# A change to a kernel

A Trainium2 kernel in raw Bass. Each change is traced through the code before it is run; then its result is given, and at the end why.

## The kernel

This version passes the check below. Parts that the changes do not touch are left out, as marked.

~~~python
from contextlib import ExitStack
import concourse.bass as bass
from concourse import mybir
P = 128
NBATCH, SEQ, D = 8, 256, 256
T = NBATCH * SEQ
NT = T // P
BLK = 512
NB = T // BLK
KD = D // P
H, HD = 16, 16
GH = P // HD
F = 1024
NF = F // P
E0, E1 = 9, 4
NLEAF, LEAFW, DEPTH, TREES = 16, 64, 4, 3
# ... lines 17 to 19 left out
BIG = 1.0e30
ALU = mybir.AluOpType
ACT = mybir.ActivationFunctionType
AXX = mybir.AxisListType.X
# ... lines 24 to 28 left out
ds = bass.ds
# ... lines 30 to 34 left out
    ROWS[_name] = (sum(n for _, n in ROWS.values()), _n)
NCOLS = sum(n for _, n in COLS.values())
# ... lines 37 to 52 stand in the diff
T_CHOSEN, T_PLACED, T_STEPS = 12, 35, 38
def wait(eng, sem, value):
    if not isinstance(value, int) or value > 0:
        eng.wait_ge(sem, value)
def decoder_kernel(nc, a, out):
    ctx = ExitStack()
    with ctx:
# ... lines 60 to 68 left out
        def psem(name):
            phase_sems.append(nc.alloc_semaphore(name=name))
            return phase_sems[-1]
# ... lines 72 to 76 left out
        xnT = sb("xnT", [P, KD, T])
        ctxT = sb("ctxT", [P, KD, T])
        wbuf = sb("wbuf", [P, 3, 4096])
        hbuf = sb("hbuf", [P, 4096])
        vbuf = sb("vbuf", [P, 4096])
# ... lines 82 to 90 left out
        xs = sb("xs", [P, 2, D])
        ts = sb("ts", [P, 2, D])
# ... lines 93 to 108 left out
        ident = sb("ident", [P, P])
# ... lines 110 to 114 left out
        rank = sb("rank", [P, E0 - 1])
        logit = sb("logit", [P, NT, E0 - 1])
        rt = sb("rt", [P, 3, NT, E0 - 1])
# ... lines 118 to 120 left out
        step_exp = sb("step_exp", [P, TREES * TSTEPS], I32)
# ... lines 122 to 129 left out
        ps = ctx.enter_context(nc.psum_tensor("ps", [P, 8, 512], F32))
# ... lines 131 to 134 left out
        w1 = [wbuf[:, s, 0:2048].rearrange("p (k f) -> p k f", k=KD) for s in range(3)]
        w2 = [wbuf[:, s, 2048:4096].rearrange("p (f d) -> p f d", f=NF) for s in range(3)]
# ... lines 137 to 170 left out
        class Norm:
            LINKS = 7
            def __init__(self, name, per, w=2):
                self.per, self.w = per, w
                self.link = psem(name + "_link")
                self.rstd = psem(name + "_rstd")
                self.centred = psem(name + "_centred")
# ... lines 178 to 229 left out
        def transpose_pair(pe, bank, src):
            for k in range(KD):
                for t in range(2):
                    ins = pe.transpose(ps[:, bank, k * SEQ + t * P:k * SEQ + (t + 1) * P], src[:, t, k * P:(k + 1) * P], ident[:, :])
            return ins
# ... lines 235 to 237 left out
        def phase_setup():
            cst = psem("cst")
# ... lines 240 to 245 left out
            xs4 = hbuf[:, 3072:4096].rearrange("p (t d) -> p t d", t=4)
            ctx_rows = a["ctx"].rearrange("(t p) d -> p t d", p=P)
            with nc.Block() as block:
# ... lines 249 to 266 left out
                def _(pool):
# ... lines 268 to 279 left out
                    zeros = rt[:, 0, :, :].rearrange("p a b -> p (a b)")
# ... lines 281 to 312 left out
                def _(pe):
                    pe.wait_ge(cst, 4)
                    with pe.Fori(0, NB) as blk:
                        for u in range(2):
                            pe.wait_ge(nrm.link, nrm.done(blk, 0))
                            wait(pe, kept[2 * u], blk)
                            transpose_pair(pe, 2 * u, xs4[:, 2 * u:2 * u + 2, :]).then_inc(turned, 1)
                            pe.wait_ge(ctx_in[u], blk * 16 + 16)
                            wait(pe, kept[2 * u + 1], blk)
                            transpose_pair(pe, 2 * u + 1, prob[:, u].rearrange("p a b s -> p (a b) s")).then_inc(turned, 1)
        def phase_heads(l, sync_tail):
# ... lines 324 to 346 left out
            link = psem(n + "link")
# ... lines 348 to 350 left out
            kmb = [hbuf[:, i * 2048:(i + 1) * 2048].rearrange("p (e g s) -> p e g s", e=2, g=KD) for i in range(2)]
            va = [vbuf[:, i * 1024:(i + 1) * 1024].rearrange("p (t h c) -> p t h c", t=2, h=H) for i in range(2)]
            PT = wbuf[:, 1:3, :].rearrange("p a (b h s) -> p (a b) h s", h=2, s=SEQ)
# ... lines 354 to 361 stand in the diff
                b, rest = divmod(unit - AT[kind], UNITS)
                if rest or not 0 <= b < NBATCH or (kind in ("K0", "K1", "Q0", "Q1") and b % 2):
# ... lines 364 to 398 left out
            with nc.Block() as block:
# ... lines 400 to 403 left out
                def _(pool):
# ... lines 405 to 425 left out
                    def below_diagonal(b, k):
                        g, kt, p = st_tile(k)
# ... lines 428 to 459 left out
                def _(act):
                    def keep_keys(b, m):
# ... lines 462 to 465 left out
                        bias = col("L0_bk", m) if l == 0 else 0.0
                        act.activation(kT[:, m, :], ps[:, a_bank(f"K{m}", b), :], ACT.Identity, bias=bias).then_inc(a_free, 1)
                    def keep_queries(b, m):
                        blk = b // 2
                        act.wait_ge(a_full, a_no[f"Q{m}", b] + 1)
                        bias = col("L0_bq", m) if l == 0 else 0.0
# ... lines 472 to 782 left out
            h_full = psem(n + "h_full")
            h_in = psem(n + "h_in")
# ... lines 785 to 789 left out
            g_full = psem(n + "g_full")
            g_in = psem(n + "g_in")
# ... lines 792 to 799 left out
            link = psem(n + "link")
            tabled = psem(n + "tabled")
            expw = psem(n + "expw")
            cst = psem(n + "cst")
            sent = psem(n + "sent")
# ... lines 805 to 810 left out
            t_full = psem(n + "t_full")
# ... lines 812 to 824 left out
            second = nc.alloc_sbuf_tensor_at(f"{n}second", [P, n_exp, NF * D], F32, offset=places["wbuf"] + 2 * 4 * 4096)
# ... lines 826 to 829 left out
            def hidden(f):
                return ps[:, f % 4, 0:FINE]
# ... lines 832 to 834 left out
            def ring(eng, step):
                for s in range(2 * FIRST):
                    step(s, s % 2, s // 2, False)
                with eng.Fori(FIRST, pairs) as i:
                    for v in range(2):
                        step(i * 2 + v, v, i, False)
                step(steps - 1, 0, pairs, True)
# ... lines 842 to 856 left out
                    def step(ins):
                        count[0] += 1
                        ins.then_inc(link, 1)
                        dve.wait_ge(link, count[0])
# ... lines 861 to 981 left out
                    def ring_step(s, v, k, last):
                        dve.wait_ge(y_full[v], k + 1)
                        dve.wait_ge(y_st[v], k * 16)
                        dve.wait_ge(ld_b[v], k * 32 + 32)
                        dve.tensor_tensor(y_sb[v], ps[:, 4 + v, 0:D], b2_sb[:, v, :], ALU.add).then_inc(y_out[v], 1)
# ... lines 987 to 1117 left out
                    def rows_in(s):
                        act.wait_ge(g_full, s + 1)
                        act.activation(xgT, ps[:, 6, 0:KD * FINE].rearrange("p (k t) -> p k t", k=KD), ACT.Identity).then_inc(g_in, 1)
                    def ring_step(s, v, k, last):
                        act.wait_ge(ld_b[v], k * 32 + 32)
                        for f in range(NF):
                            act.wait_ge(h_full, (s + lead) * NF + (f + 1))
                            act.activation(hs[:, f, :], hidden(f), func, bias=b1_sb[:, v, f:f + 1]).then_inc(h_in, 1)
                        if not last:
                            rows_in(s + 1)
# ... lines 1128 to 1213 left out
                    def rows_T(v, k):
                        pe.wait_ge(ld_g[v], k * 16 + 16)
                        for kk in range(KD):
                            ins = pe.transpose(ps[:, 6, kk * FINE:(kk + 1) * FINE], xg_sb[v][:, kk * P:(kk + 1) * P], ident[:, :])
                        ins.then_inc(g_full, 1)
# ... lines 1219 to 1282 left out
            h_full = psem(n + "h_full")
            h_in = psem(n + "h_in")
# ... lines 1285 to 1287 left out
            g_full = psem(n + "g_full")
            g_in = psem(n + "g_in")
# ... lines 1290 to 1297 left out
            link = psem(n + "link")
            tabled = psem(n + "tabled")
            cst = psem(n + "cst")
            sent = psem(n + "sent")
# ... lines 1302 to 1306 left out
            t_full = psem(n + "t_full")
# ... lines 1308 to 1323 left out
            def hidden(f):
                return ps[:, f % 4, 0:FINE]
# ... lines 1326 to 1328 left out
            def ring(eng, step):
                for s in range(2 * FIRST):
                    step(s, s % 2, s // 2, False)
                with eng.Fori(FIRST, pairs) as i:
                    for v in range(2):
                        step(i * 2 + v, v, i, False)
                step(steps - 1, 0, pairs, True)
# ... lines 1336 to 1350 left out
                    def step(ins):
                        count[0] += 1
                        ins.then_inc(link, 1)
                        dve.wait_ge(link, count[0])
# ... lines 1355 to 1441 left out
                    def ring_step(s, v, k, last):
                        dve.wait_ge(y_full[v], k + 1)
                        dve.wait_ge(y_st[v], k * 16)
                        dve.wait_ge(ld_b[v], k * 32 + 32)
                        dve.tensor_tensor(y_sb[v], ps[:, 4 + v, 0:D], b2_sb[:, v, :], ALU.add).then_inc(y_out[v], 1)
# ... lines 1447 to 1547 left out
                    def rows_in(s):
                        act.wait_ge(g_full, s + 1)
                        act.activation(xgT, ps[:, 6, 0:KD * FINE].rearrange("p (k t) -> p k t", k=KD), ACT.Identity).then_inc(g_in, 1)
                    def ring_step(s, v, k, last):
                        act.wait_ge(ld_b[v], k * 32 + 32)
                        for f in range(NF):
                            act.wait_ge(h_full, s * NF + (f + 1))
                            act.activation(hs[:, f, :], hidden(f), func, bias=b1_sb[:, v, f:f + 1]).then_inc(h_in, 1)
                        if not last:
                            rows_in(s + 1)
# ... lines 1558 to 1618 left out
                    def rows_T(v, k):
                        pe.wait_ge(ld_g[v], k * 16 + 16)
                        for kk in range(KD):
                            ins = pe.transpose(ps[:, 6, kk * FINE:(kk + 1) * FINE], xg_sb[v][:, kk * P:(kk + 1) * P], ident[:, :])
                        ins.then_inc(g_full, 1)
# ... lines 1624 to 1795 left out
        class Single:
            def __init__(self, n):
                self.s_full = psem(n + "s_full")
                self.maxed = psem(n + "maxed")
                self.e_in = psem(n + "e_in")
                self.p_full = psem(n + "p_full")
                self.p_in = psem(n + "p_in")
# ... lines 1803 to 1817 left out
            def exps(self, act, blk, from_psum):
                for u in range(2):
                    for qt in range(2):
# ... lines 1821 to 1823 left out
                        act.activation(dst, src, ACT.Exp, bias=negmax[:, u, qt, 0:1], accum_out=rowsum[:, u, qt, 0:1]).then_inc(self.e_in, 1)
            def turned(self, act, blk):
                for u in range(2):
                    act.wait_ge(self.p_full, blk * 2 + (u + 1))
                    act.activation(probT[:, u].rearrange("p a b -> p (a b)"), ps[:, 6 + u, :], ACT.Identity).then_inc(self.p_in, 1)
# ... lines 1829 to 1836 stand in the diff
            counted = psem(n + "counted")
            cst = psem(n + "cst")
            r_full = psem(n + "r_full")
            r_in = psem(n + "r_in")
            ld_leafm = psem(n + "ld_leafm")
# ... lines 1842 to 1857 stand in the diff
            t_in = psem(n + "t_in")
            o_full = psem(n + "o_full")
            o_in = psem(n + "o_in")
            rg = psem(n + "rg")
# ... lines 1862 to 1868 stand in the diff
                return hbuf[:, o:o + w]
            decs, chA, chB = (hb(i * LT * NLEAF, LT * NLEAF).rearrange("p (t l) -> p t l", l=NLEAF) for i in range(3))
            o = 3 * LT * NLEAF
            chosen, s1, s2, tmp = (hb(o + i * LT * NPAIR, LT * NPAIR) for i in range(4))
            o += 4 * LT * NPAIR
            pq, pn, pa, pb = (hb(o + i * PT, PT) for i in range(4))
            flags = hb(o + 4 * PT, 2 * LT).rearrange("p (t f) -> p t f", f=2)
            upper, ones = oT[:, 0, 0:P], oT[:, 0, P:2 * P]
# ... lines 1877 to 1910 stand in the diff
                    count = [0]
                    def step(ins):
# ... lines 1913 to 1918 stand in the diff
                    nb = small[:, E1:].unsqueeze(1).broadcast_to([P, NT // 2, TREES * NODES])
# ... lines 1920 to 1932 left out
                    first, second = src[:, :, 0::2], src[:, :, 1::2]
                    by_tree = lambda x, e: x.rearrange("p (t e) -> p t e", e=e)
                    step(dve.tensor_tensor(by_tree(chosen, NPAIR), first, second, ALU.add))
                    assert count[0] == T_CHOSEN, count[0]
                    step(dve.tensor_reduce(flags[:, :, 0], first, AXX, ALU.add))
# ... lines 1938 to 1945 stand in the diff
                    step(dve.tensor_copy(s1, total))
                    src, dst, sh = s1, s2, 1
                    while sh < NT:
                        dve.tensor_copy(by_tile(dst)[:, 0:sh, :], by_tile(src)[:, 0:sh, :])
                        step(dve.tensor_tensor(by_tile(dst)[:, sh:, :], by_tile(src)[:, sh:, :], by_tile(src)[:, 0:NT - sh, :], ALU.add))
                        src, dst, sh = dst, src, 2 * sh
# ... lines 1952 to 1960 stand in the diff
                        dve.tensor_copy(by_tree(dst, NPAIR)[:, :, 0:sh], by_tree(src, NPAIR)[:, :, 0:sh])
                        step(dve.tensor_tensor(by_tree(dst, NPAIR)[:, :, sh:], by_tree(src, NPAIR)[:, :, sh:], by_tree(src, NPAIR)[:, :, 0:NPAIR - sh], ALU.add))
# ... lines 1963 to 1965 left out
                    step(dve.tensor_tensor(by_tile(place), by_tile(place), pq.unsqueeze(1).broadcast_to([P, NT, PT]), ALU.add))
                    step(dve.tensor_tensor(tmp, chosen, place, ALU.mult))
# ... lines 1968 to 1996 stand in the diff
                            for qt in range(2):
                                dve.wait_ge(at.s_full, blk * 4 + (2 * u + qt + 1))
                                dve.tensor_reduce(negmax[:, u, qt, 0:1], ps[:, 2 * u + qt, 0:SEQ], AXX, ALU.max, negate=True).then_inc(at.maxed, 1)
# ... lines 2000 to 2014 left out
                        wait(dve, n_full, blk * 2)
# ... lines 2016 to 2071 stand in the diff
                    pool.wait_ge(link, T_PLACED)
                    pool.wait_ge(zeroed, 48)
                    for r in range(TREES):
                        for t in range(NT):
                            pool.indirect_dma_start(a[f"xt{r}"], bass.IndirectOffsetOnAxis(rowt[:, t * TREES + r:t * TREES + r + 1], 0),
                                                    x_row(t), None).then_inc(sent[r], 16)
# ... lines 2078 to 2117 stand in the diff
                                act.wait_ge(t_full, blk * 4 + (2 * i + u + 1))
                                act.activation(dst[:, :, u * SEQ:(u + 1) * SEQ], ps[:, 2 * i + u, :].rearrange("p (k t) -> p k t", k=KD),
                                               ACT.Identity, scale=(1.0 if i else D ** -0.5)).then_inc(t_in, 1)
# ... lines 2121 to 2126 left out
                def _(pe):
# ... lines 2128 to 2134 left out
                    for j in range(NT // 2):
                        wait(pe, r_in, max(0, j - 3))
# ... lines 2137 to 2140 left out
                        ins.then_inc(r_full, 1)
                    pe.wait_ge(link, T_CHOSEN)
# ... lines 2143 to 2187 stand in the diff
                        at.turn(pe, blk)
                        pe.wait_ge(got_v[blk], 64)
                        wait(pe, o_in, blk * 2)
                        for u in range(2):
                            pe.wait_ge(at.p_in, blk * 2 + (u + 1))
# ... lines 2193 to 2199 stand in the diff
                    norm_T(NB - 1)
        def phase_padded(sync_tail):
# ... lines 2202 to 2236 left out
            with nc.Block() as block:
                @block.sync
                def _(sp):
                    sp.dma_start(padi, a["pad"].unsqueeze(0).broadcast_to([P, T])).then_inc(ld_pad, 16)
# ... lines 2241 to 2310 left out
                def _(dve):
# ... lines 2312 to 2319 left out
                    def mask(blk):
                        for u in range(2):
                            sc = prob[:, u, :, 1, :]
                            pm, pa = (x[:, blk * BLK + u * SEQ:blk * BLK + (u + 1) * SEQ].unsqueeze(1).broadcast_to([P, 2, SEQ]) for x in (padm, pada))
                            done = (blk * 2 + u) * 2
# ... lines 2325 to 2330 left out
                    def outputs(blk):
                        for u in range(2):
                            dve.wait_ge(e_in, blk * 2 + (u + 1))
                            dve.reciprocal(rinv[:, u, :, 0], rowsum[:, u, :, 0]).then_inc(inv, 1)
                            dve.wait_ge(inv, blk * 2 + (u + 1))
                            dve.wait_ge(o_full, blk * 2 + (u + 1))
                            for t in range(2):
                                ins = dve.scalar_tensor_tensor(ts4[:, 2 * u + t, :], ps[:, 2 + u, t * D:(t + 1) * D], rinv[:, u, t, 0:1],
                                                               rowsA[:, 1, :], ALU.mult, ALU.add)
                            ins.then_inc(o_in, 1)
                        dve.wait_ge(o_in, blk * 2 + 2)
# ... lines 2342 to 2460 left out
        def phase_last():
# ... lines 2462 to 2470 left out
            h_full, h_in = psem(n + "h_full"), psem(n + "h_in")
            y_full, y_in = psem(n + "y_full"), psem(n + "y_in")
# ... lines 2473 to 2475 left out
            with nc.Block() as block:
# ... lines 2477 to 2548 left out
                def _(pe):
                    with pe.Fori(0, NB) as blk:
# ... lines 2551 to 2560 left out
                        for u in range(2):
# ... lines 2562 to 2569 left out
                            ins.then_inc(y_full, 1)
        LAST_LOAD = (0, 2)
        def during_attn0(sp):
            zero = rt[:, :, :, :].rearrange("p a b c -> p (a b c)")[:, 0:ROW]
            for r in range(TREES):
                sp.dma_start(a[f"xt{r}"].rearrange("(n p) d -> p n d", p=P),
                             zero.unsqueeze(1).broadcast_to([P, TSTEPS * SUB // P, ROW])).then_inc(zeroed, 16)
# ... lines 2577 to 2605 left out
        phase_last()
def tree_records(v):
# ... lines 2608 to 2629 stand in the diff
    from concourse.bass_utils import run_bass_kernel_spmd
    v = {k: np.asarray(x) for k, x in inputs.items()}
    def colsof(x, n):
        return x.reshape(n, P).T
    arrays = {
# ... lines 2635 to 2641 left out
        "rep": np.stack([np.tile(v[f"L1_xattn_{w}"].T, (GH, 1)) for w in ("Wq", "Wk", "Wv")], axis=1),
# ... lines 2643 to 2672 left out
    for r in range(TREES):
        a[f"xt{r}"] = nc.dram_tensor(f"tree{r}_rows", (TSTEPS * SUB, ROW), F32).ap()
        a[f"yt{r}"] = nc.dram_tensor(f"tree{r}_outputs", (TSTEPS * SUB, D), F32).ap()
    a["yg"] = nc.dram_tensor("expert_outputs", (XROWS, D), F32).ap()
# ... lines 2677 to 2679 left out
~~~

## The check

Each version is built for the chip and then run in the instruction-level simulator with its race detector on. The run must end, and the outputs must be finite and agree with the reference within bounds. A version can fail by a data race, a semaphore race, a deadlock, NaN or inf, wrong values, a read of memory that it has not written, or a refusal by the build. The simulator fills memory that was never written with NaN and refuses most reads of bytes that still belong to an earlier tile. The race detector takes semaphore waits and drains, with what follows from them, as order. Queue order serves between TensorE's matmuls and transposes, except in the row-tile case below; on another engine it does not order a compute instruction's write after an earlier compute instruction's read, whatever the distance. It also counts as data races, when nothing orders them, two engines on one PSUM bank and 32-partition quadrant, reads included; two matmuls from different row tiles of one tiling mode into one bank and quadrant; and two Pool instructions in which different Q7 cores both read or both write the same 16 partitions, the cores being counted from each operand's start partition. A wait on an engine's compute instruction covers its earlier compute instructions. Most reads of SBUF or PSUM bytes last written under another tensor's name are refused, padding included.

## Change 1, to the kernel above

~~~diff
--- before.py
+++ after.py
@@ -37,16 +37,17 @@
 NROWS = sum(n for _, n in ROWS.values())
 NSMALL = E1 + TREES * NODES
 NGATEW = (E0 - 1) + E1 + TREES * NODES
-SUB = 256
-STEPS_OF = tuple((n - e) // SUB + e for e, n in ((E0 - 1, 2 * T), (E1, T)))
+SUB = P
 FINE = P
 FINE_OF = tuple((n - e) // FINE + e for e, n in ((E0 - 1, 2 * T), (E1, T)))
 XROWS = 2 * T + max(FINE_OF) * FINE
 NPAIR = NLEAF // 2
 TSTEPS = (T - NPAIR) // SUB + NPAIR
 NFLAG = 2 * TREES
-ROW = D + NFLAG
-REC = 2 * D + 1
+NPART = 3 * NFLAG
+ROW = D + NPART
+ROUND = 6
+REC = 2 * NPAIR * D
 EXP_LINK = 13
 CHOSEN_LINK = (14, 7)
 EXPERT_LINK = (30, 22)
@@ -354,8 +355,8 @@
             avs = [prob[:, i].rearrange("p a b s -> p (a b) s") for i in range(2)]
             ctx_tok = [probT[:, i] for i in range(2)]
             UNITS, LAG = 8, 10
-            AT = {"K0": -6, "K1": -5, "Q0": -4, "Q1": -3, "NMT": 9, "V": 12, "AV0": 16, "AV1": 20,
-                  "TOK0": 22, "TOK1": 23, "BACK": 25, "WO": 27, "LNT": 32}
+            AT = {"K0": -6, "K1": -6, "Q0": -4, "Q1": -4, "NMT": 8, "V": 12, "AV0": 16, "AV1": 20,
+                  "TOK0": 22, "TOK1": 22, "BACK": 24, "WO": 26, "LNT": 32}
             LAST = (NBATCH - 1) * UNITS + AT["LNT"]
             units = range(AT["K0"], LAST + 1)
             def due(kind, unit):
@@ -1829,8 +1830,6 @@
         vtok = rowsF[:, 4:8, :]
         def phase_trees(sync_tail):
             n = "L2f_"
-            SLOTS = 3
-            PER = TSTEPS // SLOTS
             TOTAL = TREES * TSTEPS
             nodes = psem(n + "nodes")
             link = psem(n + "link")
@@ -1842,16 +1841,18 @@
             blank = psem(n + "blank")
             leafm_in = psem(n + "leafm_in")
             sent = [psem(n + f"sent{r}") for r in range(TREES)]
-            ld_g = [psem(n + f"ld_g{v}") for v in range(SLOTS)]
-            ld_r = [psem(n + f"ld_r{v}") for v in range(SLOTS)]
+            ld_w2 = [psem(n + f"ld_tree{r}") for r in range(TREES)]
+            ld_b2 = psem(n + "ld_b2")
+            part = psem(n + "part")
+            placed = psem(n + "placed")
+            ld_g = [psem(n + f"ld_g{v}") for v in range(ROUND)]
             g_full = psem(n + "g_full")
-            g_in = psem(n + "g_in")
-            f_in = psem(n + "f_in")
+            x_in = psem(n + "x_in")
             h_full = psem(n + "h_full")
             h_in = psem(n + "h_in")
-            y_full = [psem(n + f"y_full{v}") for v in range(SLOTS)]
-            y_out = [psem(n + f"y_out{v}") for v in range(SLOTS)]
-            y_st = [psem(n + f"y_st{v}") for v in range(SLOTS)]
+            y_full = psem(n + "y_full")
+            y_out = psem(n + "y_out")
+            y_st = [psem(n + f"y_st{v}") for v in range(ROUND)]
             got = [psem(n + f"got{r}") for r in range(2)]
             got_v = [psem(n + f"got_v{blk}") for blk in range(NB)]
             t_full = psem(n + "t_full")
@@ -1862,7 +1863,7 @@
             n_full = psem(n + "n_full")
             xT_in = psem(n + "xT_in")
             nrm = Norm(n + "norm", 1, 4)
-            xs4 = hbuf[:, 0:1024].rearrange("p (t d) -> p t d", t=4)
+            xs4 = wbuf[:, 0, 0:1024].rearrange("p (t d) -> p t d", t=4)
             at = Single(n)
             LT, PT = TREES * NT, NPAIR * TREES
             def hb(o, w):
@@ -1877,34 +1878,61 @@
             stepno = dec[:, :, :, :].rearrange("p a b c -> p (a b c)")[:, 0:TSTEPS]
             stage_flat = stage[:, :, :].rearrange("p k t -> p (k t)")
             def x_row(i):
-                return vbuf[:, i * ROW:(i + 1) * ROW] if i < NT - 1 else stage_flat[:, 0:ROW]
-            leafm_room = stage_flat[:, ROW:ROW + TREES * P // 2]
-            leafm = leafm_room.bitcast(BF16).rearrange("p (r c) -> p r c", r=TREES)
-            leafm_ld = rt[0:NFLAG, :, :, :].rearrange("p a b c -> p (a b c)")
+                if i < NT - 2:
+                    return vbuf[:, i * ROW:(i + 1) * ROW]
+                return stage_flat[:, (i - NT + 2) * ROW:(i - NT + 3) * ROW]
+            leafm_room = stage_flat[:, 2 * ROW:2 * ROW + P // 2]
+            leafm = leafm_room.bitcast(BF16)
+            lead = rt[0:NPART, :, :, :].rearrange("p a b c -> p (a b c)")
+            leafm_ld, own = lead[:, 0:P], lead[:, P:P + TREES]
             prob_flat = prob[:, :, :, :, :].rearrange("p a b c s -> p (a b c s)")
             probT_flat = probT[:, :, :, :].rearrange("p a b s -> p (a b s)")
             att_flat = attw[:, 0].rearrange("p w k n -> p (w k n)")
             q_flat, k_flat = (x[:, :, :].rearrange("p k t -> p (k t)") for x in (qT, kT))
-            rows = [prob_flat[:, v * 2 * ROW:(v + 1) * 2 * ROW].rearrange("p (t d) -> p t d", t=2) for v in range(SLOTS)]
-            rec = [att_flat[:, v * REC:(v + 1) * REC] for v in range(SLOTS)]
-            b2r = [q_flat[:, v * D:(v + 1) * D] for v in range(SLOTS)]
-            hid = q_flat[:, SLOTS * D:SLOTS * D + SUB]
-            xT = k_flat[:, 0:KD * SUB].rearrange("p (k t) -> p k t", k=KD)
-            flagTb_room = k_flat[:, KD * SUB:KD * SUB + SLOTS * SUB // 2]
-            flagTb = [flagTb_room[:, v * SUB // 2:(v + 1) * SUB // 2].bitcast(BF16) for v in range(SLOTS)]
-            flagT = [ts[:, 0, :], ts[:, 1, :], xs[:, 0, :]]
-            y_sb = [probT_flat[:, v * 2 * D:(v + 1) * 2 * D].rearrange("p (t d) -> p t d", t=2) for v in range(SLOTS)]
-            outs = [x.rearrange("p (t d) -> p t d", t=NT) for x in (wbuf[:, 1, :], wbuf[:, 2, :], vbuf[:, :])]
-            def ring(eng, step):
+            rows = [prob_flat[:, v * ROW:(v + 1) * ROW] for v in range(ROUND)]
+            y_sb = [probT_flat[:, v * D:(v + 1) * D] for v in range(ROUND)]
+            hid = [q_flat[:, v * SUB:(v + 1) * SUB] for v in range(3)]
+            xT = [k_flat[:, v * D:(v + 1) * D] for v in range(3)]
+            flagT_room = k_flat[:, 3 * D:3 * D + 3 * SUB // 2]
+            flagT = [flagT_room[:, v * SUB // 2:(v + 1) * SUB // 2].bitcast(BF16) for v in range(3)]
+            b2_room = att_flat[:, 0:NPAIR * D // 2]
+            b2T = b2_room.bitcast(BF16)
+            w1s = [att_flat[:, NPAIR * D // 2 + v * D:NPAIR * D // 2 + (v + 1) * D] for v in range(3)]
+            b1c = att_flat[:, NPAIR * D // 2 + 3 * D:NPAIR * D // 2 + 3 * D + TREES * NPAIR].rearrange("p (r e) -> p r e", r=TREES)
+            w1r, w2r = ([wbuf[:, r % 2, i * NPAIR * D:(i + 1) * NPAIR * D].rearrange("p (e c) -> p e c", e=NPAIR) for r in range(TREES)] for i in range(2))
+            b2x = probT_flat[0:NFLAG, 0:NPAIR * D]
+            b2_mid, b2_low = (prob_flat[0:NFLAG, i * NPAIR * D // 2:(i + 1) * NPAIR * D // 2].bitcast(BF16) for i in range(2))
+            def out_tile(r, t):
+                if r == 1:
+                    b, j = t // 4, t % 4
+                    return xnT[:, j // 2, b * BLK + (j % 2) * D:b * BLK + (j % 2 + 1) * D]
+                return (hbuf if r == 0 else vbuf)[:, t * D:(t + 1) * D]
+            def turn_outputs(pe, bank, r, t0):
+                for k in range(KD):
+                    for t in range(2):
+                        ins = pe.transpose(ps[:, bank, k * SEQ + t * P:k * SEQ + (t + 1) * P], out_tile(r, t0 + t)[:, k * P:(k + 1) * P], ident[:, :])
+                return ins
+            class Step:
+                def __init__(self, r, i, j, ahead):
+                    n = r * TSTEPS + j + ahead
+                    self.g = n + i * ROUND
+                    if isinstance(i, int):
+                        r = self.g // TSTEPS
+                    self.r, self.s = r, self.g - r * TSTEPS
+                    self.v3, self.v, self.k = n % 3, n % ROUND, i + n // ROUND
+                def expert(self, eng):
+                    return eng.value_load(step_exp[0:1, ds(self.s + self.r * TSTEPS, 1)], min_val=0, max_val=NPAIR - 1)
+            def ring(eng, step, whole=TSTEPS // ROUND):
                 for r in range(TREES):
-                    whole = PER - (r == TREES - 1)
-                    with eng.Fori(0, whole) as i:
-                        for v in range(SLOTS):
-                            step(r, i * SLOTS + (r * TSTEPS + v), v, i + r * PER, False)
-                for v in range(SLOTS):
-                    step(TREES - 1, TOTAL - SLOTS + v, v, TREES * PER - 1, v == SLOTS - 1)
-            def after(v, k):
-                return (v + 1) % SLOTS, k + (v == SLOTS - 1)
+                    first = int(r == 0)
+                    if first:
+                        for j in range(ROUND):
+                            step(lambda ahead: Step(0, 0, j, ahead))
+                    with eng.Fori(first, whole) as i:
+                        for j in range(ROUND):
+                            step(lambda ahead: Step(r, i, j, ahead))
+                    for s in range(whole * ROUND, TSTEPS):
+                        step(lambda ahead: Step(r, s // ROUND, s % ROUND, ahead))
             with nc.Block() as block:
                 @block.vector
                 def _(dve):
@@ -1913,6 +1941,11 @@
                         count[0] += 1
                         ins.then_inc(link, 1)
                         dve.wait_ge(link, count[0])
+                    dve.wait_ge(ld_b2, 16)
+                    dve.wait_ge(part, 1)
+                    dve.tensor_tensor(b2x, b2x, b2T[0:NFLAG], ALU.subtract).then_inc(part, 1)
+                    dve.wait_ge(part, 3)
+                    dve.tensor_tensor(b2x, b2x, b2_mid, ALU.subtract).then_inc(part, 1)
                     dve.wait_ge(nodes, 1)
                     raw = chB.rearrange("p t l -> p (t l)")[:, 0:LT * NODES]
                     half = NT // 2 * TREES * NODES
@@ -1938,8 +1971,10 @@
                     step(dve.tensor_reduce(flags[:, :, 1], second, AXX, ALU.add))
                     dve.wait_ge(r_in, NT // 2)
                     per_tok = flags.rearrange("p (t r) f -> p t (r f)", t=NT)
-                    step(dve.tensor_copy(vbuf[:, 0:(NT - 1) * ROW].rearrange("p (t d) -> p t d", d=ROW)[:, :, D:ROW], per_tok[:, 0:NT - 1, :]))
-                    step(dve.tensor_copy(x_row(NT - 1)[:, D:ROW], per_tok[:, NT - 1, :]))
+                    for room, first, last in ((vbuf, 0, NT - 2), (stage_flat, NT - 2, NT)):
+                        w = last - first
+                        to = room[:, 0:w * ROW].rearrange("p (t d) -> p t d", d=ROW)[:, :, D:ROW].rearrange("p t (c f) -> p t c f", c=3)
+                        step(dve.tensor_copy(to, per_tok[:, first:last, :].unsqueeze(2).broadcast_to([P, w, 3, NFLAG])))
                     dve.wait_ge(counted, 1)
                     by_tile = lambda x: x.rearrange("p (t e) -> p t e", e=PT)
                     before, total = ps[:, 6, 0:NT * PT], ps[:, 7, 0:NT * PT]
@@ -1952,9 +1987,10 @@
                     step(dve.tensor_tensor(dst, src, total, ALU.subtract))
                     step(dve.tensor_tensor(dst, dst, before, ALU.add))
                     place = dst
-                    step(dve.tensor_scalar(pq, by_tile(src)[:, NT - 1, :], 1.0 / SUB, 1.0, ALU.mult, ALU.add))
-                    below = tmp[:, 0:PT * 8].rearrange("p (e j) -> p e j", j=8)
-                    step(dve.tensor_tensor(below, pq.unsqueeze(2).broadcast_to([P, PT, 8]), rank[:, :].unsqueeze(1).broadcast_to([P, PT, 8]), ALU.is_gt))
+                    step(dve.tensor_scalar(pq, by_tile(src)[:, NT - 1, :], 1.0 / SUB, None, ALU.mult))
+                    dve.wait_ge(cst, 3)
+                    below = tmp[:, 0:PT * NT].rearrange("p (e j) -> p e j", j=NT)
+                    step(dve.tensor_tensor(below, pq.unsqueeze(2).broadcast_to([P, PT, NT]), stepno[:, 0:NT].unsqueeze(1).broadcast_to([P, PT, NT]), ALU.is_gt))
                     step(dve.tensor_reduce(pn, below, AXX, ALU.add))
                     src, dst, other, sh = pn, pa, pb, 1
                     while sh < NPAIR:
@@ -1968,29 +2004,31 @@
                     step(dve.tensor_reduce(flags[:, :, 0], by_tree(tmp, NPAIR), AXX, ALU.add))
                     step(dve.tensor_copy(rowt[:, :], flags[:, :, 0]))
                     assert count[0] == T_PLACED, count[0]
-                    dve.wait_ge(cst, 3)
-                    full = tmp[:, 0:TOTAL * NPAIR].rearrange("p (r s e) -> p r s e", r=TREES, e=NPAIR)
-                    step(dve.tensor_tensor(full, by_tree(src, NPAIR).unsqueeze(2).broadcast_to([P, TREES, TSTEPS, NPAIR]),
+                    wide = hb(0, TOTAL * NPAIR)
+                    step(dve.tensor_tensor(wide.rearrange("p (r s e) -> p r s e", r=TREES, e=NPAIR),
+                                           by_tree(src, NPAIR).unsqueeze(2).broadcast_to([P, TREES, TSTEPS, NPAIR]),
                                            stepno.unsqueeze(1).unsqueeze(3).broadcast_to([P, TREES, TSTEPS, NPAIR]), ALU.is_le))
                     pair_of = s1[:, 0:TOTAL] if place is s2 else s2[:, 0:TOTAL]
-                    step(dve.tensor_reduce(pair_of, tmp[:, 0:TOTAL * NPAIR].rearrange("p (s e) -> p s e", e=NPAIR), AXX, ALU.add))
-                    for r in range(TREES):
-                        e = slice(r * TSTEPS, (r + 1) * TSTEPS)
-                        ins = dve.tensor_scalar(step_exp[:, e], pair_of[:, e], float(NPAIR - 1), float(r * NPAIR), ALU.min, ALU.add)
-                    step(ins)
+                    step(dve.tensor_reduce(pair_of, wide.rearrange("p (s e) -> p s e", e=NPAIR), AXX, ALU.add))
+                    step(dve.tensor_scalar(step_exp[:, :], pair_of, float(NPAIR - 1), None, ALU.min))
                     assert count[0] == T_STEPS, count[0]
                     dve.wait_ge(blank, 1)
-                    def flags_in(g, v):
-                        dve.wait_ge(g_full, g + 1)
-                        dve.tensor_copy(flagT[v][0:NFLAG], ps[0:NFLAG, 7, 0:SUB])
-                        dve.tensor_copy(flagTb[v][0:NFLAG], ps[0:NFLAG, 7, 0:SUB]).then_inc(f_in, 1)
-                    def ring_step(r, g, v, k, last):
-                        if not last:
-                            flags_in(g + 1, after(v, k)[0])
-                        dve.wait_ge(y_full[v], k + 1)
-                        dve.wait_ge(y_st[v], k * 16)
-                        dve.tensor_copy(y_sb[v], ps[:, 3 + v, :].rearrange("p (t d) -> p t d", t=2)).then_inc(y_out[v], 1)
-                    flags_in(0, 0)
+                    dve.wait_ge(ld_leafm, 16)
+                    def rows_in(s):
+                        if not isinstance(s.s, int) or s.s <= 2:
+                            dve.wait_ge(ld_w2[s.r], 16)
+                        e = s.expert(dve)
+                        wait(dve, y_full, s.g - 2)
+                        dve.tensor_copy(w1s[s.v3], w1r[s.r][:, ds(e, 1), :][:, 0, :])
+                        dve.wait_ge(g_full, s.g + 1)
+                        dve.tensor_copy(xT[s.v3], ps[:, s.v3, 0:D])
+                        dve.tensor_scalar(flagT[s.v3][0:NPART], ps[0:NPART, s.v3, D:D + SUB], own[:, s.r:s.r + 1], None, ALU.mult).then_inc(x_in, 1)
+                    def ring_step(at_step):
+                        s = at_step(2)
+                        if s.r < TREES:
+                            rows_in(s)
+                    rows_in(Step(0, 0, 0, 0))
+                    rows_in(Step(0, 0, 1, 0))
                     ring(dve, ring_step)
                     for blk in range(NB):
                         for u in range(2):
@@ -2016,56 +2054,45 @@
                         nrm.result(dve, blk, 0, lambda t: xs4[:, t, :], xp)
                 @block.sync
                 def _(sp):
-                    sp.dma_start(leafm_ld, a["leafm"]).then_inc(ld_leafm, 16)
+                    sp.dma_start(lead[:, 0:P + TREES], a["leafm"]).then_inc(ld_leafm, 16)
+                    sp.dma_start(b2x, a["L2_b2r"]).then_inc(ld_b2, 16)
+                    def load_tree(r):
+                        sp.dma_start(wbuf[:, r % 2, :], a["L2_rec"][r, :, 0:REC]).then_inc(ld_w2[r], 16)
+                    load_tree(0)
+                    load_tree(1)
+                    sp.dma_start(b1c, a["L2_rec"][:, :, REC:REC + NPAIR].rearrange("r p e -> p r e")).then_inc(ld_b2, 16)
                     sync_tail(sp)
-                    def load_weights(r, s, v, k):
-                        e = sp.value_load(step_exp[0:1, ds(s + r * TSTEPS, 1)], min_val=0, max_val=TREES * NPAIR - 1)
-                        wait(sp, y_full[v], k)
-                        sp.dma_start(rec[v], a["L2_rec"][ds(e, 1)].rearrange("e p c -> (e p) c")).then_inc(ld_r[v], 16)
-                        sp.dma_start(b2r[v][0:NFLAG], a["L2_b2r"][ds(e, 1)].rearrange("e p d -> (e p) d")).then_inc(ld_r[v], 16)
-                    def load_rows_of(r, s, v):
-                        wait(sp, g_full, s + (r * TSTEPS - SLOTS + 1))
-                        sp.dma_start(rows[v], a[f"xt{r}"][ds(s * SUB, SUB)].rearrange("(t p) d -> p t d", p=P)).then_inc(ld_g[v], 16)
-                    def store(r, s, v, k):
-                        sp.wait_ge(y_out[v], k + 1)
-                        sp.dma_start(a[f"yt{r}"][ds(s * SUB, SUB)].rearrange("(t p) d -> p t d", p=P), y_sb[v]).then_inc(y_st[v], 16)
-                    def rest(r, s, v, k):
-                        if isinstance(s, int) and s < SLOTS:
-                            store(r - 1, s + TSTEPS - SLOTS, v, k - 1)
-                        else:
-                            store(r, s - SLOTS, v, k - 1)
-                        load_weights(r, s, v, k)
-                        if isinstance(s, int) and s == TSTEPS - 1:
-                            if r < TREES - 1:
-                                sp.wait_ge(sent[r + 1], NT * 16)
-                                load_rows_of(r + 1, 0, 0)
-                        else:
-                            load_rows_of(r, s + 1, (v + 1) % SLOTS)
                     sp.wait_ge(blank, 1)
-                    sp.wait_ge(link, T_STEPS)
-                    for v in range(SLOTS):
-                        load_weights(0, v, v, 0)
+                    sp.wait_ge(part, 5)
+                    for i, src in enumerate((b2_mid, b2_low)):
+                        sp.dma_start(b2T[(i + 1) * NFLAG:(i + 2) * NFLAG], src).then_inc(placed, 16)
+                    sp.wait_ge(placed, 32)
+                    def load_rows_of(s):
+                        wait(sp, g_full, s.g - (ROUND - 1))
+                        sp.dma_start(rows[s.v], a[f"xt{s.r}"][ds(s.s * SUB, SUB)]).then_inc(ld_g[s.v], 16)
+                    def store(s):
+                        sp.wait_ge(y_out, s.g + 1)
+                        sp.dma_start(a[f"yt{s.r}"][ds(s.s * SUB, SUB)], y_sb[s.v]).then_inc(y_st[s.v], 16)
+                    def ring_step(at_step):
+                        done, coming = at_step(0), at_step(8)
+                        store(done)
+                        if isinstance(done.s, int) and done.r == 0 and done.s == TSTEPS - 1:
+                            load_tree(2)
+                        if coming.r < TREES:
+                            if isinstance(coming.s, int) and coming.s == 0:
+                                sp.wait_ge(sent[coming.r], NT * 16)
+                            load_rows_of(coming)
                     sp.wait_ge(sent[0], NT * 16)
-                    for s in range(SLOTS + 1):
-                        load_rows_of(0, s, s % SLOTS)
-                    for r in range(TREES):
-                        if r:
-                            for v in range(SLOTS):
-                                rest(r, v, v, r * PER)
-                        with sp.Fori(1, PER - 1) as i:
-                            for v in range(SLOTS):
-                                rest(r, i * SLOTS + v, v, i + r * PER)
-                        for v in range(SLOTS):
-                            rest(r, TSTEPS - SLOTS + v, v, r * PER + PER - 1)
-                    for v in range(SLOTS):
-                        store(TREES - 1, TSTEPS - SLOTS + v, v, TREES * PER - 1)
+                    for s in range(8):
+                        load_rows_of(Step(0, 0, s, 0))
+                    ring(sp, ring_step, TSTEPS // ROUND - 1)
                 @block.gpsimd
                 def _(pool):
                     pool.memset(ones, 1.0).then_inc(cst, 1)
                     pool.wait_ge(cst, 1)
                     pool.affine_select(out=upper, in_=ones, pattern=[[1, P]], compare_op=ALU.is_gt, fill=0.0,
                                        base=0, channel_multiplier=-1).then_inc(cst, 1)
-                    for room in (q_flat[:, 0:SLOTS * D], flagTb_room, leafm_room, ts[:, :, :], xs[:, 0, :]):
+                    for room in (flagT_room, leafm_room, b2_room):
                         ins = pool.memset(room, 0.0)
                     ins.then_inc(blank, 1)
                     pool.iota(stepno, pattern=[[1, TSTEPS]], base=0, channel_multiplier=0, allow_small_or_imprecise_dtypes=True).then_inc(cst, 1)
@@ -2078,40 +2105,54 @@
                     for r in range(TREES):
                         pool.wait_ge(sent[r], NT * 16)
                     for r in range(TREES):
-                        for v in range(SLOTS):
-                            pool.wait_ge(y_st[v], PER * (r + 1) * 16)
+                        for v in range(ROUND):
+                            pool.wait_ge(y_st[v], len(range(v, TSTEPS * (r + 1), ROUND)) * 16)
                         for t in range(NT):
-                            pool.indirect_dma_start(outs[r][:, t, :], None, a[f"yt{r}"],
+                            pool.indirect_dma_start(out_tile(r, t), None, a[f"yt{r}"],
                                                     bass.IndirectOffsetOnAxis(rowt[:, t * TREES + r:t * TREES + r + 1], 0)).then_inc(got[r] if r < 2 else got_v[t // 4], 16)
                     for blk in range(NB):
                         nrm.power(pool, blk, 0)
                 @block.scalar
                 def _(act):
+                    act.wait_ge(blank, 1)
+                    act.wait_ge(ld_b2, 16)
+                    act.activation(b2T[0:NFLAG], b2x, ACT.Identity).then_inc(part, 1)
+                    act.wait_ge(part, 2)
+                    act.activation(b2_mid, b2x, ACT.Identity).then_inc(part, 1)
+                    act.wait_ge(part, 4)
+                    act.activation(b2_low, b2x, ACT.Identity).then_inc(part, 1)
                     for j in range(NT // 2):
                         act.wait_ge(r_full, j + 1)
                         for t in range(2):
                             ins = act.activation(x_row(2 * j + t)[:, 0:D], ps[:, j % 4, t * D:(t + 1) * D], ACT.Identity)
                         ins.then_inc(r_in, 1)
                     act.wait_ge(ld_leafm, 16)
-                    act.wait_ge(blank, 1)
-                    act.activation(leafm[0:NFLAG].rearrange("p r c -> p (r c)"), leafm_ld, ACT.Identity).then_inc(leafm_in, 1)
-                    def rows_in(g):
-                        act.wait_ge(g_full, g + 1)
-                        act.activation(xT, ps[:, 6, :].rearrange("p (k t) -> p k t", k=KD), ACT.Identity).then_inc(g_in, 1)
-                    def ring_step(r, g, v, k, last):
-                        act.wait_ge(ld_r[v], k * 32 + 32)
-                        act.wait_ge(h_full, g + 1)
-                        act.activation(hid, ps[:, v, 0:SUB], ACT.Relu, bias=rec[v][:, REC - 1:REC]).then_inc(h_in, 1)
-                        if not last:
-                            rows_in(g + 1)
+                    act.activation(leafm[0:NPART], leafm_ld, ACT.Identity).then_inc(leafm_in, 1)
+                    act.wait_ge(ld_b2, 32)
+                    act.wait_ge(link, T_STEPS)
+                    def hidden(s):
+                        e = s.expert(act)
+                        wait(act, y_full, s.g - 2)
+                        act.wait_ge(h_full, s.g + 1)
+                        act.activation(hid[s.v3], ps[:, 3 + s.v3, 0:SUB], ACT.Relu, bias=b1c[:, s.r, ds(e, 1)]).then_inc(h_in, 1)
+                    def outputs(s):
+                        act.wait_ge(y_full, s.g + 1)
+                        if not isinstance(s.k, int) or s.k:
+                            act.wait_ge(y_st[s.v], s.k * 16)
+                        act.activation(y_sb[s.v], ps[:, 3 + s.v3, SUB:SUB + D], ACT.Identity).then_inc(y_out, 1)
+                    def ring_step(at_step):
+                        s = at_step(1)
+                        if s.r < TREES:
+                            hidden(s)
+                        outputs(at_step(0))
                     def norm_T(blk):
                         for u in range(2):
                             act.wait_ge(n_full, blk * 2 + (u + 1))
                             store_T(act, xnT, 6 + u, blk, u).then_inc(xT_in, 1)
-                    rows_in(0)
+                    hidden(Step(0, 0, 0, 0))
                     ring(act, ring_step)
-                    for v in range(SLOTS):
-                        act.wait_ge(y_st[v], TREES * PER * 16)
+                    for v in range(ROUND):
+                        act.wait_ge(y_st[v], len(range(v, TOTAL, ROUND)) * 16)
                     for blk in range(NB):
                         for i, dst in enumerate((qT, kT)):
                             for u in range(2):
@@ -2143,45 +2184,52 @@
                     pe.wait_ge(cst, 2)
                     pe.matmul(ps[:, 6, 0:LT * NPAIR], upper, chosen, start=True, stop=True)
                     pe.matmul(ps[:, 7, 0:LT * NPAIR], ones, chosen, start=True, stop=True).then_inc(counted, 1)
-                    def rows_T(v, k):
-                        pe.wait_ge(ld_g[v], k * 16 + 16)
-                        transpose_pair(pe, 6, rows[v])
-                        for t in range(2):
-                            ins = pe.transpose(ps[0:NFLAG, 7, t * P:(t + 1) * P], rows[v][:, t, D:ROW], ident[:, :])
-                        ins.then_inc(g_full, 1)
-                    def ring_step(r, g, v, k, last):
-                        pe.wait_ge(g_in, g + 1)
-                        pe.wait_ge(f_in, g + 1)
-                        pe.wait_ge(ld_r[v], k * 32 + 32)
-                        w1r, w2r = rec[v][:, 0:D], rec[v][:, D:2 * D]
-                        for kk in range(KD):
-                            pe.matmul(ps[:, v, 0:SUB], w1r[:, kk * P:(kk + 1) * P], xT[:, kk, :], start=(kk == 0), stop=False)
-                        pe.matmul(ps[:, v, 0:SUB], leafm[:, r, :], flagTb[v], start=False, stop=True).then_inc(h_full, 1)
-                        if not last:
-                            rows_T(*after(v, k))
-                        wait(pe, y_out[v], k)
-                        pe.wait_ge(h_in, g + 1)
-                        for t in range(2):
-                            o = ps[:, 3 + v, t * D:(t + 1) * D]
-                            pe.matmul(o, hid[:, t * P:(t + 1) * P], w2r, start=True, stop=False)
-                            ins = pe.matmul(o, flagT[v][:, t * P:(t + 1) * P], b2r[v], start=False, stop=True)
-                        ins.then_inc(y_full[v], 1)
+                    def rows_T(s):
+                        pe.wait_ge(ld_g[s.v], s.k * 16 + 16)
+                        for k in range(KD):
+                            pe.transpose(ps[:, s.v3, k * P:(k + 1) * P], rows[s.v][:, k * P:(k + 1) * P], ident[:, :])
+                        pe.transpose(ps[0:NPART, s.v3, D:D + SUB], rows[s.v][:, D:ROW], ident[:, :]).then_inc(g_full, 1)
+                    def first_product(s):
+                        pe.wait_ge(x_in, s.g + 1)
+                        wait(pe, y_out, s.g - 2)
+                        h = ps[:, 3 + s.v3, 0:SUB]
+                        for k in range(KD):
+                            pe.matmul(h, w1s[s.v3][:, k * P:(k + 1) * P], xT[s.v3][:, k * P:(k + 1) * P], start=(k == 0), stop=False)
+                        pe.matmul(h, leafm, flagT[s.v3], start=False, stop=True).then_inc(h_full, 1)
+                    def second_product(s):
+                        e = s.expert(pe)
+                        pe.wait_ge(h_in, s.g + 1)
+                        y = ps[:, 3 + s.v3, SUB:SUB + D]
+                        pe.matmul(y, hid[s.v3], w2r[s.r][:, ds(e, 1), :][:, 0, :], start=True, stop=False)
+                        pe.matmul(y, flagT[s.v3], b2T.rearrange("p (e d) -> p e d", e=NPAIR)[:, ds(e, 1), :][:, 0, :], start=False, stop=True).then_inc(y_full, 1)
+                    def ring_step(at_step):
+                        coming, near = at_step(2), at_step(1)
+                        if coming.r < TREES:
+                            rows_T(coming)
+                        if near.r < TREES:
+                            first_product(near)
+                        second_product(at_step(0))
                     def norm_T(blk):
                         pe.wait_ge(nrm.link, nrm.done(blk, 0))
                         wait(pe, xT_in, blk * 2)
                         for u in range(2):
                             transpose_pair(pe, 6 + u, xs4[:, 2 * u:2 * u + 2, :]).then_inc(n_full, 1)
                     pe.wait_ge(leafm_in, 1)
-                    rows_T(0, 0)
+                    pe.wait_ge(placed, 32)
+                    for r in range(2):
+                        pe.wait_ge(ld_w2[r], 16)
+                    pe.wait_ge(link, T_STEPS)
+                    rows_T(Step(0, 0, 0, 0))
+                    rows_T(Step(0, 0, 1, 0))
+                    first_product(Step(0, 0, 0, 0))
                     ring(pe, ring_step)
-                    for v in range(SLOTS):
-                        pe.wait_ge(y_out[v], TREES * PER)
+                    pe.wait_ge(y_out, TOTAL)
                     for blk in range(NB):
                         wait(pe, at.e_in, blk * 4)
                         for i in range(2):
                             pe.wait_ge(got[i], NT * 16)
                             for u in range(2):
-                                transpose_pair(pe, 2 * i + u, outs[i][:, blk * 4 + 2 * u:blk * 4 + 2 * u + 2, :]).then_inc(t_full, 1)
+                                turn_outputs(pe, 2 * i + u, i, blk * 4 + 2 * u).then_inc(t_full, 1)
                         pe.wait_ge(t_in, blk * 4 + 4)
                         at.scores(pe, blk)
                         wait(pe, xT_in, max(0, blk - 1) * 2)
@@ -2193,7 +2241,7 @@
                             for t in range(2):
                                 for kt in range(2):
                                     ins = pe.matmul(ps[:, 4 + u, t * D:(t + 1) * D], probT[:, u, kt, t * P:(t + 1) * P],
-                                                    outs[2][:, blk * 4 + 2 * u + kt, :], start=(kt == 0), stop=(kt == 1))
+                                                    out_tile(2, blk * 4 + 2 * u + kt), start=(kt == 0), stop=(kt == 1))
                             ins.then_inc(o_full, 1)
                         if blk:
                             norm_T(blk - 1)
@@ -2608,22 +2656,22 @@
     import numpy as np
     out = []
     for t in "qkv":
-        w1 = v[f"L2_ffn_{t}_w1"].reshape(NPAIR, 2, KD, P, LEAFW).transpose(0, 3, 2, 1, 4).reshape(NPAIR, P, D)
-        out.append(np.concatenate([w1, v[f"L2_ffn_{t}_w2"].reshape(NPAIR, P, D), v[f"L2_ffn_{t}_b1"].reshape(NPAIR, P, 1)], axis=2))
-    return np.concatenate(out)
+        w1 = v[f"L2_ffn_{t}_w1"].reshape(NPAIR, 2, KD, P, LEAFW).transpose(3, 0, 2, 1, 4).reshape(P, NPAIR * D)
+        w2 = v[f"L2_ffn_{t}_w2"].reshape(NPAIR, P, D).transpose(1, 0, 2).reshape(P, NPAIR * D)
+        out.append(np.concatenate([w1, w2, v[f"L2_ffn_{t}_b1"].reshape(NPAIR, P).T], axis=1))
+    return np.stack(out)
 def tree_biases(v):
     import numpy as np
-    out = np.zeros((TREES, NPAIR, NFLAG, D), np.float32)
-    for r, t in enumerate("qkv"):
-        out[r, :, 2 * r:2 * r + 2] = v[f"L2_ffn_{t}_b2"].reshape(NPAIR, 2, D)
-    return out.reshape(TREES * NPAIR, NFLAG, D)
+    return np.concatenate([v[f"L2_ffn_{t}_b2"].reshape(NPAIR, 2, D).transpose(1, 0, 2).reshape(2, NPAIR * D) for t in "qkv"])
 def leaf_masks():
     import numpy as np
-    out = np.zeros((NFLAG, TREES, 2, LEAFW), np.float32)
+    out = np.zeros((NPART, P + TREES), np.float32)
     for r in range(TREES):
         for leaf in range(2):
-            out[2 * r + leaf, r, 1 - leaf] = -BIG
-    return out.reshape(NFLAG, TREES * P)
+            out[2 * r + leaf, (1 - leaf) * LEAFW:(2 - leaf) * LEAFW] = -BIG
+            for part in range(3):
+                out[part * NFLAG + 2 * r + leaf, P + r] = 1.0
+    return out
 def kernel(**inputs):
     import numpy as np
     import concourse.bacc as bacc
~~~

### Trace

1. Hunks in diff order.
 - Constants: SUB 256→128, so TSTEPS=(2048-8)//128+8=23 and TOTAL=69. NPART=18, ROW=274, ROUND=6, REC=4096.
 - `AT`: attention units K1, Q1, NMT, TOK1, BACK, WO move.
 - Semaphores: `ld_w2`, `ld_b2`, `part`, `placed`, `x_in` are new, and `y_full`/`y_out` become single.
 - Buffers: xs4 to wbuf slot 0; rows, y_sb, hid, xT, flagT, b2T, w1s, b1c, trees in wbuf slots 0/1; out tiles in hbuf, xnT, vbuf.
 - `Step`/`ring`: 6-step rounds with look-ahead.
 - DVE, SP, Pool, ACT, PE bodies are rewritten for it; host arrays are re-laid.

2. AT: K1 joins K0 at -6, and Q1 joins Q0 at -4. The schedule is generated from `due`, and the bank choice `a_bank` and the handlers are mostly left out. The printed lines neither confirm nor refute a clash, so no finding rests here.

3. Ring arithmetic. Does look-ahead stay in the right tree? With whole=3, r=0 runs steps 0..5 unrolled, 6..17 in `Fori(1,3)`, then 18..22. Ahead 2 reaches 19 inside the loop, below 23. SP uses whole=2: the loop ends at 11, and ahead 8 reaches 19. Tail steps have integer i, and `r = self.g // TSTEPS` moves 23 to tree 1, s=0. Since i*6 is a multiple of 3 and 6, v3 and v hold. At r=1, i=0, j=0, ahead=2: n=25, v=1, k=4, s=2. Correct.

4. PE against DVE on banks 0..2. `rows_T(g+2)` rewrites bank (g+2)%3, last read for step g-1. PE passed `pe.wait_ge(x_in, s.g + 1)` for g-1 one trip earlier, which is x_in≥g. Closed by that line.

5. PE against ACT on banks 3..5. `first_product(g+1)` reuses the bank of g-2 and waits y_out≥g-1, so outputs 0..g-2 are evacuated. `second_product(g)` starts a group in the bank holding hidden g, after `h_in` g+1, so the clear of the whole bank's bits destroys no open group. ACT reads y after `y_full` g+1.

6. Operand slots. `rows_in(g+2)` rewrites w1s, xT and flagT of step g-1 after y_full≥g, and second_product(g-1) is the last reader of flagT. `hidden(g+1)` rewrites hid of g-2 after y_full≥g-1. Both close on those counts.

7. Deadlock? Pre-ring, SP loads 0..7; loads 6 and 7 need g_full 1 and 2, which PE gives with `rows_T` 0 and 1. At trip g, SP loads g+8 after g_full≥g+3, given by PE's rows_T(g+2) in the same trip. DVE's rows_in(g+2) needs y_full≥g, already past. No cycle appears. For the stores, `outputs` waits y_st≥16k, and the next store in that slot needs y_out g+1.

8. Tree reload. `load_tree(2)` writes wbuf slot 0 after store(22), i.e. y_out≥23, so all products of tree 0 are over. PE waits only `ld_w2` 0 and 1, but DVE waits `ld_w2[2]` before x_in, and PE waits on x_in. Ordered.

9. Routing arithmetic. pq=count/128 compared with stepno 0..15 gives ceil(count/128); tmp holds 24*16=384 of 384. The step counts do not change: two flag copies, then three steps from T_PLACED to T_STEPS, so 35 and 38 stand. `wide` takes 552 of the 768 words of dead `decs`. `cst` 3 is awaited before stepno is read.

10. Space. vbuf 14*274=3836 of 4096. stage_flat runs to 612, probT_flat to 2048, att_flat to 1816; `stage`, `probT` and `attw` are allocated in lines left out. The rt lead is 131 of 384. The extents in `stage`, `probT` and `attw` stay unverified.

11. Outputs in xnT: tile t of tree 1 lies in the columns of its own block, and norm_T(blk) is called after that block was turned. hbuf is gathered into after every `y_st`, hence after the last DVE use. What `sync_tail` touches is not printed.

12. Bias split: ACT writes b2T (part 1), DVE subtracts (2), ACT mid (3), DVE subtracts (4), ACT low (5). Each wait matches the alternation. ACT waits `blank` before writing b2T, and SP waits part 5 and then placed 32. The chain is sound once b2x has landed; what guards that landing is the next question.

13. `ld_b2`. SP issues `sp.dma_start(b2x, a["L2_b2r"]).then_inc(ld_b2, 16)`, then load_tree(0), load_tree(1), then `sp.dma_start(b1c, ...).then_inc(ld_b2, 16)`. Between the two there is no wait on SP. The consumers are `act.wait_ge(ld_b2, 16)` and `dve.wait_ge(ld_b2, 16)` for b2x, and later `act.wait_ge(ld_b2, 32)`.
 Can 16 be met without b2x landed? The Trainium skill's DMA page says that a DMA's 16 is a sum over engines that finish independently, that an issuing queue's completions are not FIFO, and that two DMAs in flight on one semaphore can fill each other's count. b2x has 6 partitions on its destination, so it may run on few engines while b1c spreads over up to 16. Increments of b1c can help to fill the 16 before b2x has landed.

14. Does anything hold b1c back until the 16 is seen? ACT waits `blank` first, but that delays the consumer, not the second DMA. SP reaches its first visible wait, `sp.wait_ge(blank, 1)`, after both issues. The full count 32 is awaited only later. So the first wait of 16 can be met by different increments, and the reads of b2x behind it are unordered with its load.

15. Do the other shared counts have this shape? `placed` is awaited at 32, its full total; `sent`, `got` and the Pool's `y_st` waits are on full sums; `ld_g[v]` and `y_st[v]` have one transfer in flight per slot. Only `ld_b2` has a partial wait with two DMAs outstanding.

16. Weighing. The ring's order and counts hold where printed; unseen sizes remain a smaller risk of a refused build. The ambiguous `ld_b2` ≥ 16 is in the program on every schedule, at the start of the tree phase. The associated unordered read of b2x could be reported as a data race, but the root and likeliest report is the semaphore. The forecast is a semaphore race.

Verdict before the run: it fails with a semaphore race (chance of passing: 8 in 100).

### Result

The version failed with a semaphore race.

~~~text
SemaphoreRace: Activation (I-13246) waits for semaphore $128 L2f_ld_b2 >= 16, which can be met by SP (I-12432) (incremented it to 16) and also by SP (I-12435) (incremented it to 32): on hardware the wait may pass after either.
~~~

## Trying a fix

Steps 13 and 14 found it: Activation's `act.wait_ge(ld_b2, 16)` is the message's wait, SP I-12432 is likely the `b2x` load and I-12435 the `b1c` load. The repair must order the second load's increments after the first's; SP's own wait needs no new semaphore.

~~~diff
--- before.py
+++ after.py
@@ -2061,4 +2061,5 @@
                     load_tree(0)
                     load_tree(1)
+                    sp.wait_ge(ld_b2, 16)
                     sp.dma_start(b1c, a["L2_rec"][:, :, REC:REC + NPAIR].rearrange("r p e -> p r e")).then_inc(ld_b2, 16)
                     sync_tail(sp)
~~~

With SP held until 16, only the `b2x` load can meet the waits of ACT and DVE, and 32 still means both loads. SP's new wait depends on a load already issued, so it closes no cycle, and it adds no semaphore or space. The printed counts of `part`, `placed`, `y_st` and the ring close on recount. What remains is a second fault in left-out lines, such as the moved attention units or the unseen buffer extents. Chance of passing: 77 in 100.

The patched version passed the check.

The run confirms that SP's wait removes the semaphore race and that no second fault shows in the simulator; the patched version was not run on a chip. The patch cures the fault but adds more order than needed: it gives up the overlap of the `b2x` and `b1c` loads and holds `sync_tail(sp)` back until `b2x` has landed. The try says that the repair must order the second load's increments after the first's; that is too strict, since a semaphore of its own for the `b1c` load would also remove the fault, without that order. No other printed place needs mending.

## Why change 1 failed

The rule that decides the case comes from the Trainium skill's DMA page: a DMA's 16 sums the increments of engines that finish independently, so two DMAs in flight on one semaphore can fill each other's count. An increment that a wait does not count is safe when it is ordered after the ones counted, which SP's wait provides. It serves `dve.wait_ge(ld_b2, 16)` as well.

Before the change, `ld_r[v]` also took two loads, but its waits asked for `k * 32 + 32`, the full sum of both.

A chip could be harmed: that page reports stale reads on trn2 from this pattern. Here ACT and DVE could read `b2x` before it has landed and spoil the bias parts (not run).

The trace in hindsight. The forecast was right, by the real cause. Steps 13 and 14 decided it, and they hold.

Step 15 is right that `ld_g[v]` has one transfer in flight per slot, though it does not say why: load 6 reuses slot 0 after `g_full` 1, which follows PE's wait on `ld_g[0]`, so the earlier load has landed. It is false that the Pool's `y_st` waits are all on full sums: for tree 0, `y_st[0]` is awaited at 64 of a final 192. These waits are safe because ACT's `outputs` waits for `s.k * 16` on the slot before the next store there can be issued; the conclusion holds. In step 11, "after every `y_st`" is too wide in the same way: the gathers into `hbuf` wait only for tree 0's stores. Those stores follow PE's `pe.wait_ge(link, T_STEPS)`, and DVE's last use of `hbuf` is before that count, so the conclusion holds there too.

Step 4 is false in "one trip earlier": `first_product` runs one step ahead, so the wait for step g-1 stands two trips earlier, in trip g-2. The bank is still protected.

Step 2 rested on left-out lines, as did three of the sizes in step 10 and `sync_tail` in step 11. The patched version passed with these places unchanged, apart from SP reaching `sync_tail` later, which settles them for the simulator only.

To carry over. When two DMAs increment one semaphore, check that no wait that counts only the first can be reached while both are in flight. Otherwise give each load its own semaphore, or order the issue of the second after the first has landed or after every wait that counts only the first.
